# A change to a kernel

A Trainium2 kernel in raw Bass. Each change is traced through the code before it is run; then its result is given, and at the end why.

## The inputs

From the reference program:

~~~python
kernel_name = 'mk_gnn_ffn_d2_gnn_r16_5e4a3f'
~~~

The reference program's inputs, by name, type and shape:

~~~text
x: float32 [3125, 256]
src: int32 [53125]
dst: int32 [53125]
L0_gnn_Wl0: float32 [256, 512]
L0_gnn_bl0: float32 [512]
L0_gnn_Wr0: float32 [256, 512]
L0_gnn_gamma0: float32 [512]
L0_gnn_beta0: float32 [512]
L0_gnn_Wl1: float32 [512, 512]
L0_gnn_bl1: float32 [512]
L0_gnn_Wr1: float32 [512, 512]
L0_gnn_gamma1: float32 [512]
L0_gnn_beta1: float32 [512]
L0_gnn_Wl2: float32 [512, 256]
L0_gnn_bl2: float32 [256]
L0_gnn_Wr2: float32 [512, 256]
L0_gnn_gamma2: float32 [256]
L0_gnn_beta2: float32 [256]
L0_ffn_W_fx: float32 [256, 512]
L0_ffn_b_fx: float32 [512]
L0_ffn_W_x: float32 [256, 512]
L0_ffn_b_x: float32 [512]
L0_ffn_W_slice: float32 [64, 64]
L0_ffn_b_slice: float32 [64]
L0_ffn_W_q: float32 [64, 64]
L0_ffn_W_k: float32 [64, 64]
L0_ffn_W_v: float32 [64, 64]
L0_ffn_W_out: float32 [512, 256]
L0_ffn_b_out: float32 [256]
L0_ffn_temperature: float32 [1, 8, 1, 1]
L1_gnn_W1: float32 [256, 256]
L1_gnn_b1: float32 [256]
L1_gnn_W2: float32 [256, 256]
L1_gnn_b2: float32 [256]
L1_gnn_a: float32 [1]
L1_ffn_Wr: float32 [256, 8]
L1_ffn_br: float32 [8]
L1_ffn_ln_g: float32 [8, 256]
L1_ffn_ln_b: float32 [8, 256]
L1_ffn_W1: float32 [8, 256, 1024]
L1_ffn_b1: float32 [8, 1024]
L1_ffn_W2: float32 [8, 1024, 256]
L1_ffn_b2: float32 [8, 256]
~~~

## The kernel

This version passes the check below. Parts that the changes do not touch are left out, as marked.

~~~python
import concourse.bass as bass
from concourse import mybir
from contextlib import ExitStack, contextmanager
P = 128
N = 3125
EDGES = 53125
F = 256
HID = 512
T = -(-N // P)
TAIL = N - (T - 1) * P
BT = 5
NB = T // BT
BC = BT * P
TURNS = 3
XT = -(-TURNS * BT * BC // (2 * 256))
HB = BC // 2
LAST = N - (NB - 1) * BC - HB
NR = NB + 1
EC = -(-EDGES // P)
GQ = 8
GE = GQ * P
NG = EC // GQ
# ... lines 23 to 25 left out
LOOK = 4
# ... lines 27 to 32 left out
ASIZE = NB * P * AROW
# ... lines 34 to 56 left out
class Order:
    def __init__(self, eng, sem):
        self.eng, self.sem, self.base, self.n, self.turn, self.per = eng, sem, 0, 0, None, 0
    def mark(self, ins):
        ins.then_inc(self.sem, 1)
        self.n += 1
    def settle(self):
        if self.turn is None:
            self.eng.wait_ge(self.sem, self.base + self.n)
        else:
            self.eng.wait_ge(self.sem, self.turn * self.per + (self.base + self.n))
# ... lines 68 to 83 left out
def build(nc, x, src, dst, w, out):
    ctx = ExitStack()
    with ctx:
        def sb(name, shape, dt=fp32):
            return ctx.enter_context(nc.sbuf_tensor(name, shape, dt))
        def sem(name):
            return ctx.enter_context(nc.semaphore(name))
        def dram(name, shape, dt):
            return nc.dram_tensor(name, shape, dt, kind="Internal").ap()
        def runs(ap, **k):
            return ap.rearrange("p (a b) -> p a b", **k)
        at_flat = dram("at_counts", (ASIZE + GE * SPREAD, 1), fp16)
        odd_flat = dram("odd_counts", (ASIZE + GE * SPREAD, 1), fp16)
        ad_flat = dram("ad_counts", (ASIZE, 1), fp16)
        at = at_flat[0:ASIZE, :].rearrange("(b p r) a -> p b (r a)", b=NB, p=P)
        odd = odd_flat[0:ASIZE, :].rearrange("(b p r) a -> p b (r a)", b=NB, p=P)
        ad = ad_flat.rearrange("(b p r) a -> p b (r a)", b=NB, p=P)
        key_rows = dram("key_rows", (EC * P,), fp32)
# ... lines 102 to 107 left out
        xrows = sb("xrows", [P, T, F])
# ... lines 109 to 138 left out
        def halves(d):
            return (runs(h16[:, 0:T * d], a=T), runs(h16[:, T * d:2 * T * d], a=T))
# ... lines 141 to 145 left out
        turned_rows16 = xrows[:, :, :].rearrange("p t c -> p (t c)").bitcast(fp16)
        odd_chunk = [turned_rows16[:, k * BT * BC:(k + 1) * BT * BC] for k in range(2)]
        turned = [runs(turned_rows16[:, s * BT * BC:(s + 1) * BT * BC], a=BT) for s in range(TURNS)]
# ... lines 149 to 159 left out
        eweight = ring[:, 832:832 + 2 * GE - P]
        weight_ps = ps[:, 4:8, :].rearrange("p k c -> p (k c)")[:, 0:2 * GE - P]
        krow = ring[:, 2752:2752 + LOOK * GE].rearrange("p (a c) -> p a c", a=LOOK)
        ejunk = [late[:, q * GE // 2:(q + 1) * GE // 2].bitcast(fp16) for q in range(6)] + [
            ring[:, 6848 + q * GE // 2:6848 + (q + 1) * GE // 2].bitcast(fp16) for q in range(GQ - 6)]
# ... lines 165 to 183 left out
        stage_rows = runs(harena[:, 6432:6432 + T * F], a=T)
# ... lines 185 to 206 left out
        zrows, negrows = (runs(harena[:, T * (F + 2) // 2 + k * BT * F:T * (F + 2) // 2 + (k + 1) * BT * F], a=BT) for k in range(2))
        urows = runs(harena[:, 0:BT * F], a=BT)
        conv_halves = []
        for k in range(2):
            c0 = k * T * (2 * F + 2)
            conv_halves.append((runs(h16[:, c0:c0 + T * (F + 2)], a=T), runs(h16[:, c0 + T * (F + 2):c0 + T * (2 * F + 2)], a=T)))
# ... lines 213 to 219 left out
        zrows_of = {3: zrows, 1: runs(tarena[:, T * F:T * F + BT * F], a=BT)}
        negrows_of = {3: negrows, 1: runs(tarena[:, T * F + BT * F:T * F + 2 * BT * F], a=BT)}
        wroute = late[:, 600:600 + 2 * EXPERTS].rearrange("p (d e) -> p d e", d=2)
        broute = late[0:1, 616:616 + EXPERTS]
        evec_in = late[0:96, 640:640 + P]
        evec = late[:, 768:768 + 96]
        xn = runs(tarena[:, T * F:2 * T * F], a=T)
        hot_lane = runs(tarena[:, 0:2 * T * P], a=2 * T)
        hot_column = harena[:, 0:2 * T * 2 * SC].rearrange("p (j v c) -> p j v c", j=2 * T, v=2)
        w1e = [ring[:, s * 4096:s * 4096 + 2048].rearrange("p (d h) -> p d h", d=2) for s in range(2)]
        w2e = [ring[:, s * 4096 + 2048:(s + 1) * 4096].rearrange("p (k o) -> p k o", k=EK) for s in range(2)]
        hT = [harena[:, s * 2048:(s + 1) * 2048].rearrange("p (k n) -> p k n", k=EK) for s in range(2)]
        xin = [runs(harena[:, 4096 + s * CT * F:4096 + (s + 1) * CT * F], a=CT) for s in range(2)]
        xeT = [runs(harena[:, 5120 + s * 2 * CAP:5120 + (s + 1) * 2 * CAP], a=2) for s in range(2)]
        yrow = [runs(harena[:, 6170 + s * CT * F:6170 + (s + 1) * CT * F], a=CT) for s in range(2)]
        b2e = [harena[:, 7200 + s * F:7200 + (s + 1) * F] for s in range(2)]
        evc = [harena[:, 7712 + s * EV:7712 + (s + 1) * EV] for s in range(2)]
        ids = harena[0:1, 7760:7760 + CHUNKS].bitcast(i32)
        lgt = late[:, 1540:1540 + T * EXPERTS].rearrange("p (t e) -> p t e", t=T)
        pri, count, place, seg_start = (
            harena[:, 8000 + k * T * EXPERTS:8000 + (k + 1) * T * EXPERTS].rearrange("p (t e) -> p t e", t=T) for k in range(4))
        sel1, sel2, picked = (late[:, 1740 + k * T * EXPERTS:1740 + (k + 1) * T * EXPERTS].rearrange("p (t e) -> p t e", t=T) for k in range(3))
        top1, top2 = (late[:, 2340 + k * T:2340 + (k + 1) * T] for k in range(2))
        gates = late[:, 2390:2390 + 2 * T].rearrange("p (k t) -> p k t", k=2)
        rank = late[:, 2440:2440 + EXPERTS]
        pri_b = late[:, 2450:2450 + BT * EXPERTS].rearrange("p (t e) -> p t e", t=BT)
        first_b = late[:, 2490:2490 + BT]
        gate1, gate2 = gates[:, 0, :], gates[:, 1, :]
        slot_at = harena[:, 9760:9760 + 2 * T].rearrange("p (k t) -> p k t", k=2)
        slot_i, column_i = (harena[:, 9810 + k * 2 * T:9810 + (k + 1) * 2 * T].bitcast(i32) for k in range(2))
        slot_column = harena[:, 10360:10360 + 2 * T]
        slot_lane = harena[:, 10410:10410 + 2 * T]
        past = harena[:, 9920:9921]
        slot_node, slot_gate = (harena[:, 10464 + k * SC:10464 + (k + 1) * SC] for k in range(2))
        slot_pad = harena[:, 10464 + 2 * SC:10464 + 3 * SC]
        from_row, to_row = (harena[:, 10464 + k * SC:10464 + (k + 1) * SC].bitcast(i32) for k in (3, 4))
        const_i = harena[:, 10784:10784 + P].bitcast(i32)
        node_i = harena[:, 10912:10912 + T].bitcast(i32)
        trash_i = harena[:, 10944:10944 + SC].bitcast(i32)
        unit_i = late[:, 2500:2516].bitcast(i32).rearrange("p (k e) -> p k e", k=2)
        unit_n, unit_end, unit_start, unit_seg = (late[:, 2516 + k * 16:2532 + k * 16] for k in range(4))
        pair_end, pair_start = unit_end[:, 0:EXPERTS], unit_start[:, 0:EXPERTS]
        single_end, single_start = unit_end[:, EXPERTS:2 * EXPERTS], unit_start[:, EXPERTS:2 * EXPERTS]
        pair_limit, pair_base, single_shift, spilled = (late[:, 2580 + k * EXPERTS:2580 + (k + 1) * EXPERTS] for k in range(4))
        spill = late[:, 2612:2613]
        single_no_i = harena[0:1, 9928:9928 + SINGLES].bitcast(i32)
        single_no, single_past, single_half, single_far = (harena[0:1, 9936 + k * SINGLES:9936 + (k + 1) * SINGLES] for k in range(4))
        chunk_no_i = harena[0:1, 9968:9968 + CHUNKS].bitcast(i32)
        chunk_no, chunk_of = harena[0:1, 10000:10000 + CHUNKS], harena[0:1, 10032:10032 + CHUNKS]
        passed = harena[0:1, 10064:10064 + CHUNKS * EXPERTS].rearrange("p (c e) -> p c e", c=CHUNKS)
        of_single = passed.rearrange("p (g j) e -> p g j e", j=TURN)[:, :, TURN - 1, :]
        past_single = late[0:1, 2620:2620 + SINGLES * EXPERTS].rearrange("p (c e) -> p c e", c=SINGLES)
        consts_ready, filled, edges_in, x_in, zero_ready, zeroed = map(sem, (
# ... lines 273 to 279 stand in the diff
        chunk_used = [sem(f"chunk_used{q}") for q in range(NB)]
        w0_in, wr1_in, wl1_in, w2_in = map(sem, ("first_weights_in", "wr1_in", "wl1_in", "w2_in"))
        dve_order, pool_order = sem("dve_order"), sem("pool_order")
        ln_var, ln_std, bn_done = map(sem, ("ln_var", "ln_std", "bn_done"))
        sc_col, sc_row, sc_pow, sc_all, sc_ready = map(sem, ("scale_columns", "scale_across", "scale_power", "scale_spread", "scale_ready"))
        ad_turned = [sem(f"ad_turned{s}") for s in range(TURNS)]
        ad_out = [sem(f"ad_stored{s}") for s in range(TURNS)]
        def fresh(tag, *names):
            return [sem(f"{tag}_{n}") for n in names]
        ent = [fresh(f"in{l}", "rows", "hi", "lo", "tps", "tcopied", "rps", "rdone") for l in range(3)] + [fresh("in3", "rows", "lo", "tps")]
        agg = [fresh(f"agg{l}", "mean", "ops", "odone") for l in range(3)]
        deg, degdone = fresh("agg0", "deg", "degdone")
        first_summed, half_summed = sem("first_features_summed"), sem("first_half_of_last_block_summed")
        late_w = sem("late_weights_in")
        f_rows, f_tps, f_tcp, f_lg, f_sub, f_exp, f_sw, f_used, f_swc = fresh(
            "ffn", "rows", "transposed", "copied", "logits", "shifted", "exps", "weights", "weights_used", "weightsT_copied")
        f_pe, f_dve, f_act, f_bias, f_sum, f_rps, f_x = fresh("ffn", "pe", "dve", "act", "bias_added", "weights_summed", "out_rows", "x")
        conv = fresh("conv_entry", "rows", "transposed", "copied", "products", "hi", "lo")
        c_bank, c_ones, c_square, c_norm, c_sum, c_deg, c_hi, c_read, c_h, c_x = fresh(
            "conv", "bank_summed", "ones", "squares", "norms", "squares_summed", "degrees", "hi", "sums_read", "hidden", "x")
        r_rows, r_tps, r_tcp, r_lg, r_lgc = fresh("route", "rows", "transposed", "copied", "logits", "logits_copied")
        r_dve, r_pe, r_act, r_const, r_hot = fresh("route", "dve", "pe", "act", "numbers", "one_hots")
        e_xn, xn_stored, r_rank = fresh("expert", "rows", "rows_stored", "ranks")
        row_in = [sem(f"chunk_rows_in{s}") for s in range(2)]
        e_in = [sem(f"chunk_vectors_in{s}") for s in range(2)]
        w1_in = [sem(f"expert_W1_in{s}") for s in range(2)]
        w2e_in = [sem(f"expert_W2_in{s}") for s in range(2)]
        e_tps, e_xe, e_hps, e_gelu, e_yps, e_b, e_y = fresh("expert", "transposed", "inputs", "hidden", "gelus", "outputs", "biased", "rows_out")
        moe_stored, y_added, y_used, out_stored = fresh("moe", "stored", "rows_added", "rows_used", "out_stored")
        block = ctx.enter_context(nc.Block())
        def nodes(b):
# ... lines 311 to 316 stand in the diff
            return sc[:, 4:7] if k in (2, 4) else sc[:, 0:3]
        def two(ap):
            return ap.rearrange("p (h c) -> p h c", h=2)
        def three_stages(blocks, first, second, third, third_early=False):
            def turn(t, i):
                first(t, i)
                if third_early and (not isinstance(t, int) or t >= 2):
                    third(t - 2, (i - 2) % BT)
                if not isinstance(t, int) or t >= 1:
                    second(t - 1, (i - 1) % BT)
                if not third_early and (not isinstance(t, int) or t >= 2):
                    third(t - 2, (i - 2) % BT)
            for t in range(BT):
                turn(t, t)
            with blocks as b:
                for i in range(BT):
                    turn(b * BT + i, i)
            if third_early:
                third(T - 2, BT - 2)
            second(T - 1, BT - 1)
            if not third_early:
                third(T - 2, BT - 2)
            third(T - 1, BT - 1)
        def nothing(t, i):
            pass
        def before(i):
            return 2 if i >= 1 else 1
        def turn_out(k, i):
            return ps[:, i % 2, 0:F] if k == 0 else ps[:, 5, 0:F]
        def product_out(k, i):
            return ps[:, 2 + i % 2, 0:F] if k == 0 else ps[:, 6 + i % 2, 0:F]
        DIMS = [(2, 4), (4, 4), (4, 2)]
        PASSES = [1, 2, 1]
        FIRST = [0, NB, 3 * NB, 4 * NB]
        @block.sync
        def _(sp):
            sp.wait_ge(filled, 2)
            cut = (ER - 1) * RW
            for a, e in ((0, src), (1, dst)):
                for p0, p1 in ((0, 96), (96, ER - 1)):
                    sp.dma_start(eint[p0:p1, a, :], e[p0 * RW:p1 * RW].rearrange("(p c) -> p c", c=RW)).then_inc(edges_in, 16)
                sp.dma_start(eint[ER - 1:ER, a, 0:EDGES - cut], e[cut:EDGES].rearrange("(p c) -> p c", p=1)).then_inc(edges_in, 16)
            sp.dma_start(wx_in, w["L0_ffn_W_x"].rearrange("(d p) f -> p d f", p=P)).then_inc(fold_in, 16)
            sp.dma_start(wsl, w["L0_ffn_W_slice"]).then_inc(fold_in, 16)
            sp.dma_start(bxT, w["L0_ffn_b_x"].rearrange("(h c) -> c h", c=DH), allow_slow_non_contiguous=True).then_inc(fold_in, 16)
            sp.dma_start(temp_row, w["L0_ffn_temperature"].rearrange("a h b c -> a (h b c)")).then_inc(fold_in, 16)
            sp.dma_start(bsl_row, w["L0_ffn_b_slice"].rearrange("(a g) -> a g", a=1)).then_inc(fold_in, 16)
            sp.wait_ge(keys_dve, 1)
# ... lines 365 to 377 stand in the diff
                for q in range(NB):
                    sp.wait_ge(chunk_used[q], done)
                    sp.dma_start(chunk_flat[q], table[:, bass.ds(b, 1), q * BT * BC:(q + 1) * BT * BC].rearrange("p o e -> p (o e)")).then_inc(chunk_in[q], 16)
            def released(k, b):
                landed = sp.value_load(release[:, k, b:b + 1], min_val=GROUP, max_val=NG * GROUP)
                sp.nop(nofuse=True)
                sp.wait_ge((even_added, odd_added)[k], landed)
                sp.nop(nofuse=True)
            def load_even(n):
                b, q = n // NB, n % NB
                sp.wait_ge(chunk_used[q], b + 1)
                if n >= NB:
                    sp.wait_ge(sum_out[(n - NB) % 2], 16 * ((n - NB) // 2 + 1))
                sp.dma_start(chunk_flat[q], at[:, b, q * BT * BC:(q + 1) * BT * BC]).then_inc(chunk_in[q], 16)
            def load_odd(n):
                b, q = n // NB, n % NB
                if n >= 2:
                    sp.wait_ge(tables_summed, n - 1)
                sp.dma_start(odd_chunk[n % 2], odd[:, b, q * BT * BC:(q + 1) * BT * BC]).then_inc(odd_in[n % 2], 16)
            for b in range(NB - 1):
                released(0, b)
                released(1, b)
                for q in range(NB):
                    load_even(b * NB + q)
                    load_odd(b * NB + q)
            def half_of(table, q, h):
                return runs(table[:, NB - 1, q * BT * BC:(q + 1) * BT * BC], a=BT)[:, :, h * HB:(h + 1) * HB]
            def load_half_even(q, h):
                n = (NB - 1) * NB + q
                if h == 0:
                    sp.wait_ge(chunk_used[q], NB)
                    sp.wait_ge(sum_out[(n - NB) % 2], 16 * ((n - NB) // 2 + 1))
# ... lines 410 to 417 stand in the diff
                    load_half_even(q, h)
                released(1, NB - 1 + h)
                for q in range(NB):
                    load_half_odd(q, h)
            for k in range(2):
                sp.wait_ge(sum_out[k], 16 * len(range(k, NB * NB, 2)))
            for l in range(1, 3):
                with sp.Fori(0, NB) as b:
                    for k in range(PASSES[l]):
                        load_chunks(at, b, b * PASSES[l] + (FIRST[l] + k + 1))
            for s in range(TURNS):
                sp.wait_ge(ad_out[s], 16 * len(range(s, NB * NB, TURNS)))
            sp.dma_start(xrows[:, 0:XT, :], x[0:XT * P, :].rearrange("(t p) d -> p t d", p=P)).then_inc(x_in, 16)
            for c in range(4):
                with sp.Fori(0, NB) as b:
                    load_chunks(at if c % 2 == 0 else ad, b, b + (FIRST[3] + c * NB + 1))
            for q in range(NB):
                sp.wait_ge(chunk_used[q], FIRST[3] + 4 * NB + 1)
            sp.wait_ge(r_act, 2)
            for k0, k1, c0 in ((0, EK, 0), (EK, EK + 2, 64), (EK + 2, EV, 80)):
                sp.dma_start(evec_rows[:, :, k0:k1].rearrange("e p k -> p e k"),
                             evec[:, c0:c0 + EXPERTS * (k1 - k0)].rearrange("p (e k) -> p e k", e=EXPERTS), allow_slow_non_contiguous=True).then_inc(moe_stored, 16)
            sp.wait_ge(moe_stored, 16 * 3)
            sp.wait_ge(c_x, NB)
            sp.dma_start(x_sum[0:T * P, :].rearrange("(t p) d -> p t d", p=P), xrows[:, :, :]).then_inc(moe_stored, 16)
            sp.dma_start(x_sum[T * P:, :].rearrange("(t p) d -> p t d", p=P), xrows[:, 0:TR // P, :]).then_inc(moe_stored, 16)
            sp.wait_ge(r_dve, 2)
            def load_rows(c, s):
                e = bass.ds(sp.value_load(ids[:, bass.ds(c, 1)], min_val=0, max_val=EXPERTS - 1), 1)
                sp.dma_start(w1e[s], w["L1_ffn_W1"][e, :, :].rearrange("e (d p) h -> p (e d) h", p=P)).then_inc(w1_in[s], 16)
                sp.dma_start(evc[s], evec_rows[e, :, :].rearrange("e p k -> p (e k)")).then_inc(e_in[s], 16)
                return e
            def load_second(e, s):
                sp.dma_start(w2e[s], w["L1_ffn_W2"][e, :, :].rearrange("e (k p) o -> p (e k) o", p=P)).then_inc(w2e_in[s], 16)
                sp.dma_start(b2e[s], w["L1_ffn_b2"][e, :].rearrange("e o -> (e o)").partition_broadcast(P)).then_inc(w2e_in[s], 16)
            for s in range(2):
                load_second(load_rows(s, s), s)
            with sp.Fori(1, CHUNKS // 2) as g:
                for s in range(2):
                    sp.wait_ge(e_gelu, g * (2 * EK) + (s * EK - EK + 1))
                    sp.nop(nofuse=True)
                    e = load_rows(g * 2 + s, s)
                    sp.wait_ge(e_y, g * 2 + (s + 1))
                    sp.nop(nofuse=True)
                    load_second(e, s)
            sp.wait_ge(y_used, CHUNKS + 2)
            for b in range(0, NB, 2):
                r = slice(b * BC, min((b + 1) * BC, N))
                sp.dma_start(out[r, :], x_sum[r, :]).then_inc(out_stored, 16)
            sp.wait_ge(out_stored, 16 * NB)
        @block.gpsimd
        def _(pool):
# ... lines 470 to 478 left out
            o.mark(nc.gpsimd.memset(eweight, float(GE + 1)))
# ... lines 480 to 495 left out
            o.mark(nc.gpsimd.affine_select(out=eweight, in_=eweight, compare_op=ALU.is_gt, fill=1.0, base=GE - P,
                                           pattern=[[-1, 2 * GE - P]], channel_multiplier=1))
            o.settle()
            nc.gpsimd.tensor_copy(ident16[:, :], ident[:, :]).then_inc(consts_ready, 1)
            def add_group(g, table, added):
# ... lines 501 to 503 left out
                for c in range(g * GQ, (g + 1) * GQ):
                    nc.gpsimd.indirect_dma_start(
                        out=table, out_offset=bass.IndirectOffsetOnAxis(ap=eidx[:, c:c + 1], axis=0),
# ... lines 507 to 512 left out
            for g in range(0, NG, 2):
# ... lines 514 to 531 left out
            pool.dma_start(bout, w["L0_ffn_b_out"].partition_broadcast(P)).then_inc(late_w, 16)
            for k in range(2):
                pool.dma_start(wconv[k], w[f"L1_gnn_W{k + 1}"].rearrange("(d p) f -> p d f", p=P)).then_inc(late_w, 16)
                pool.dma_start(bconv[k], w[f"L1_gnn_b{k + 1}"].partition_broadcast(P)).then_inc(late_w, 16)
            pool.dma_start(slope, w["L1_gnn_a"].partition_broadcast(P)).then_inc(late_w, 16)
# ... lines 537 to 543 left out
            with pool.Fori(0, NB) as b:
                for i in range(BT):
                    r = bass.ds(b * BT + i, 1)
# ... lines 547 to 557 left out
            def gather_rows(c):
                for i in range(UNITS_OF[c]):
                    j = UNIT_AT[c] + i
                    nc.gpsimd.indirect_dma_start(out=xin[c % 2][:, i, :], out_offset=None, in_=xn_rows,
                                                 in_offset=bass.IndirectOffsetOnAxis(ap=from_row[:, j:j + 1], axis=0)).then_inc(row_in[c % 2], 16)
# ... lines 563 to 576 left out
            for c in range(CHUNKS):
                pool.wait_ge(e_y, c + 3)
                for i in range(UNITS_OF[c]):
                    j = UNIT_AT[c] + i
                    nc.gpsimd.indirect_dma_start(out=x_sum, out_offset=bass.IndirectOffsetOnAxis(ap=to_row[:, j:j + 1], axis=0),
# ... lines 582 to 588 left out
        def _(act):
# ... lines 590 to 600 left out
            for flat in (at_flat, odd_flat):
                act.dma_start(flat[ASIZE:ASIZE + GE * SPREAD, :].rearrange("(p n) a -> p (n a)", p=P), zeros16[:, 0:GE * SPREAD // P]).then_inc(zeroed, 16)
            clear(at, 0)
            clear(odd, 0)
# ... lines 605 to 609 left out
            for b in range(1, NB):
                act.wait_ge(zeroed, 32 * (b + 1))
                clear(at, b)
                clear(odd, b)
# ... lines 614 to 625 left out
            def half_nodes(b, h):
                return bass.ds(b * BC + h * HB, HB)
# ... lines 628 to 634 left out
            def half_done(l, b, h, c=HB):
                nfo = DIMS[l][1]
                rps, rdone = ent[l][5:7]
                for fo in range(nfo):
                    n = h * nfo + fo
                    wait(rps, b * (2 * nfo) + (n + 2))
                    nc.scalar.activation(tfeat[:, fo, bass.ds(b * BC + h * HB, c)], ps[:, 4 + n % 4, 0:c],
# ... lines 642 to 648 left out
            with act.Fori(0, NB) as b:
                for i in range(BT):
                    wait(rows, b * BT + (i + 1))
                    nc.scalar.activation(hh[:, bass.ds(b * BT + i, 1), :], urow[:, i:i + 1, :], ACT.Copy, scale=LN_SCALE).then_inc(hi, 1)
# ... lines 653 to 657 left out
            for n in range(NB * NB):
                b, q = n // NB, n % NB
                wait(tables_summed, n + 1 if b < NB - 1 else n + NB + 1)
# ... lines 661 to 682 left out
            for l in (1, 2):
# ... lines 684 to 688 left out
                def high_rows(b, tiles):
                    for i in tiles:
                        wait(tps, b * BT + (i + 2))
                        t = bass.ds(b * BT + i, 1)
# ... lines 693 to 737 left out
            def f_weights(t, i):
                wait(f_used, t + (BT + 1))
                nc.scalar.activation(tfeat[:, :, bass.ds(t * P, P)], ps[:, 2 + i % 2, :].rearrange("p (k c) -> p k c", k=4), ACT.Copy).then_inc(f_swc, 1)
# ... lines 741 to 753 left out
            def conv_high(t, i, k):
                wait(c_xps, t + (k * T + 1))
                nc.scalar.activation(conv_halves[0][0][:, bass.ds(t, 1), 0:F], product_out(k, i).unsqueeze(1), ACT.Copy, scale=scale_of(3 + k)[:, 0:1]).then_inc(c_high, 1)
# ... lines 757 to 762 left out
            def edge_high(c):
                wait(c_ones, 2)
                with act.Fori(0, NB) as b:
                    for i in range(BT):
                        wait(c_deg, b * BT + (c // 2 * T + i + 1))
                        nc.scalar.activation(conv_halves[1][0][:, bass.ds(b * BT + i, 1), 0:F], ps[:, i, 0:F].unsqueeze(1),
# ... lines 769 to 784 left out
            with act.Fori(0, NB) as b:
                blk = bass.ds(b * BT, BT)
# ... lines 787 to 792 left out
                act.dma_start(xn_rows[bass.ds(b * BC, BC), :].rearrange("(t p) d -> p t d", p=P), xn[:, blk, :]).then_inc(xn_stored, 16)
# ... lines 794 to 809 left out
        def _(dve):
# ... lines 811 to 840 left out
            o.mark(V.tensor_tensor(espare.rearrange("p (g q) -> p g q", q=GQ), etrash.unsqueeze(1).to_broadcast([P, NG, GQ]),
# ... lines 842 to 873 left out
            def row_stats(t):
                dve.nop(nofuse=True)
                r = bass.ds(t, 1)
                o.mark(V.bn_stats(ln_st[:, r, :].rearrange("p o s -> p (o s)"), xrows[:, r, :].rearrange("p o c -> p (o c)")))
            def layernorm_stats(k):
                o.settle()
                norm_variance(slice(0, T))
                dve.wait_ge(ln_std, k)
                step(V.reciprocal(ln_r[:, :], ln_s[:, :]))
            def normalized(dst_ap, t, rows=xrows):
                return V.tensor_scalar(dst_ap, rows[:, bass.ds(t, 1), :].rearrange("p o c -> p (o c)"), ln_mv[:, bass.ds(t, 1), 0], ln_r[:, bass.ds(t, 1)],
                                       ALU.subtract, ALU.mult)
            def half_scale(k, cols):
                V.tensor_reduce(scale_of(k)[:, 2:3], amax[:, 0:cols], AX.X, ALU.max).then_inc(sc_col, 1)
                scale_power(k)
                scale_back(k)
            def scale_power(k):
                dve.wait_ge(sc_row, k)
                step(V.tensor_reduce(sc1[:, 0:1], ps[0:1, 7, SCOL:SCOL + P], AX.X, ALU.max))
                step(V.tensor_scalar(sc1[:, 1:2], sc1[:, 0:1], 1e-30, None, ALU.max))
                V.tensor_scalar(sc1[:, 2:3].bitcast(i32), sc1[:, 1:2].bitcast(i32), 0x7F800000, None, ALU.bitwise_and).then_inc(sc_pow, 1)
            def scale_back(k):
                own = scale_of(k)
                dve.wait_ge(sc_all, k)
                step(V.tensor_scalar(own[:, 1:2], ps[:, 7, SCOL + P:SCOL + P + 1], 2.0 ** -13, None, ALU.mult))
                V.reciprocal(own[:, 0:1], own[:, 1:2]).then_inc(sc_ready, 1)
            def bn_bound(l):
                o.mark(V.scalar_tensor_tensor(out=amax[:, 0:4], in0=vec[l][:, 1, :], scalar=-1.0, in1=vec[l][:, 1, :], op0=ALU.mult, op1=ALU.max))
                o.mark(V.scalar_tensor_tensor(out=amax[:, 4:8], in0=vec[l][:, 2, :], scalar=-1.0, in1=vec[l][:, 2, :], op0=ALU.mult, op1=ALU.max))
                o.settle()
                step(V.scalar_tensor_tensor(out=amax[:, 0:4], in0=amax[:, 0:4], scalar=BN_BOUND, in1=amax[:, 4:8], op0=ALU.mult, op1=ALU.add))
            def block_releases():
                o.mark(V.tensor_copy(row_group, row_group_i))
                o.settle()
                step(V.scalar_tensor_tensor(out=eflt[:, 3, :], in0=eflt[:, 1, :], scalar=float((NB - 1) * BC + HB), in1=eflt[:, 3, :], op0=ALU.is_ge, op1=ALU.add))
                for b in range(NR):
                    o.mark(V.scalar_tensor_tensor(out=ejunk[0][0:ER, 0:RW].rearrange("p (a c) -> p a c", a=RQ), in0=eflt[:, 3, :].rearrange("p (a c) -> p a c", a=RQ),
                                                  scalar=float(b), in1=ones[0:ER, :].unsqueeze(1).to_broadcast([ER, RQ, P]), op0=ALU.is_equal, op1=ALU.mult,
                                                  accum_out=in_block[:, b:b + 1]))
                    o.settle()
                step(V.tensor_scalar(in_block, in_block, 0.5, None, ALU.is_ge))
                V.tensor_scalar(in_block, in_block, row_group, None, ALU.mult).then_inc(keys_dve, 1)
                dve.wait_ge(fold_pe, 5)
                V.tensor_reduce(last_group, ps[0:NR, 0, 0:ER], AX.X, ALU.max).then_inc(keys_dve, 1)
                dve.wait_ge(fold_pe, 6)
                groups, odd_groups = release[:, 2, :], release[:, 1, :]
                step(V.tensor_scalar(groups, ps[0:1, 0, P:P + NR], float(GE - RW), float(2 * GE), ALU.add, ALU.max))
                step(V.tensor_scalar(groups, groups, GE.bit_length() - 1, None, ALU.arith_shift_right))
                step(V.tensor_scalar(odd_groups, groups, 1, None, ALU.arith_shift_right))
                step(V.tensor_tensor(release[:, 0, :], groups, odd_groups, ALU.subtract))
                V.tensor_scalar(release[:, 0:2, :], release[:, 0:2, :], GROUP, None, ALU.mult).then_inc(keys_dve, 1)
# ... lines 925 to 931 stand in the diff
                                                     op0=ALU.is_equal, op1=ALU.mult, accum_out=ecount[:, s, q:q + 1])
                    ins.then_inc(compared, 1)
                    four = bass.ds(g, GQ)
                    dve.wait_ge(compared, i * LOOK + (ahead * LOOK + s + 1))
                    step(V.scalar_tensor_tensor(out=eshift[:, s, :], in0=ecount[:, s, :], scalar=float(GE + 1), in1=espare[:, four], op0=ALU.is_ge, op1=ALU.mult))
                    o.mark(V.tensor_scalar(evalue[:, four], ecount[:, s, :], float(GE), None, ALU.min))
                    V.tensor_tensor(eidx[:, four], eshift[:, s, :], ekey[:, four], ALU.add).then_inc(idx_ready, 1)
            edges_of(0, 0, range(0, 1))
            fold_weights()
            edges_of(0, 0, range(1, 2))
            fold_products()
            edges_of(0, 0, range(2, LOOK))
            edges_of(0, 1)
            dve.wait_ge(x_in, 32)
            with o.loop(T, 1) as t:
                row_stats(t)
            layernorm_stats(1)
            o.settle()
            block_releases()
            rows, hi, lo, tps, tcopied, rps, rdone = ent[0]
            hh, hl = halves(F)
            with o.loop_from(1, NB + 1, 2 * LOOK) as i:
                dve.wait_ge(tps, i)
                dve.wait_ge(hi, i * BT - (BT - 1))
                dve.wait_ge(lo, i * BT - (BT - 1))
                for k in range(BT):
                    normalized(urow[:, k, :], i * BT + (k - BT)).then_inc(rows, 1)
                edges_of(i, 1)
                for k in range(BT):
                    dve.wait_ge(hi, i * BT + (k + 2 - BT))
                    t = bass.ds(i * BT + (k - BT), 1)
                    V.scalar_tensor_tensor(out=hl[:, t, :], in0=urow[:, k:k + 1, :], scalar=LN_SCALE, in1=hh[:, t, :],
                                           op0=ALU.mult, op1=ALU.subtract).then_inc(lo, 1)
            with o.loop_from(NB + 2, NG // LOOK, 2 * LOOK) as i:
                edges_of(i, 0)
            for l in range(3):
                nfi, nfo = DIMS[l]
                np_ = PASSES[l]
                mean, ops, odone = agg[l]
                rdone = ent[l][6]
                dve.wait_ge(rdone, NB * 4 + 1 if l == 0 else NB * 2 * nfo + 4)
                inv = 1.0 / LN_SCALE if l == 0 else scale_of(l)[:, 1:2]
                def column_aggregate(fo):
                    o.settle()
                    o.mark(V.bn_aggr(bn_mv[:, fo, :], bn_st[:, fo, :, :].rearrange("p a s -> p (a s)")))
                def column_stats(b, fo, width):
                    dve.wait_ge(odone, b * nfo + (fo + 2))
                    for h in range(2):
                        c = HB if h == 0 else width
                        o.mark(V.bn_stats(bn_st[:, fo, bass.ds(b * 2 + h, 1), :].rearrange("p a s -> p (a s)"),
                                          tfeat[:, fo, bass.ds(b * BC + h * HB, c)]))
                def nothing_between(n):
                    pass
                def aggregated(b, width, between=nothing_between):
                    if l == 0:
                        dve.wait_ge(deg, b + 1)
                        d2 = two(deginv[:, nodes(b)])
                        step(V.tensor_scalar(d2, ps[:, 4:6, 0:HB], 1.0, None, ALU.max))
                        dve.nop(nofuse=True)
                        own = deginv[:, b * BC:min((b + 1) * BC, N)]
                        if b == NB - 1:
                            o.mark(V.memset(deginv[:, N:], 0.0))
                            o.settle()
                        V.reciprocal(own, own).then_inc(degdone, 1)
                        dve.wait_ge(degdone, b + 2)
                    if l < 2:
                        dve.wait_ge(ops, b * nfo + 1)
                    for k in range(np_):
                        for j in range(2):
                            if j == 0:
                                dve.wait_ge(first_summed, b * np_ + (FIRST[l] + k + 1))
                            else:
                                dve.wait_ge(chunk_used[NB - 1], b * np_ + (FIRST[l] + k + 2))
                            V.scalar_tensor_tensor(out=two(feat[:, 2 * k + j, :]), in0=ps[:, 2 * j:2 * j + 2, 0:HB], scalar=inv,
                                                   in1=two(deginv[:, nodes(b)]), op0=ALU.mult, op1=ALU.mult).then_inc(mean, 1)
                    between(0)
                    for fo in range(nfo):
                        if l < 2:
                            dve.wait_ge(ops, b * nfo + (fo + 2))
                            k = 4 + 2 * (fo % 2)
                            V.tensor_tensor(two(tfeat[:, fo, nodes(b)]), ps[:, k:k + 2, 0:HB], two(tfeat[:, fo, nodes(b)]), ALU.add).then_inc(odone, 1)
                        else:
                            dve.wait_ge(mean, b * 2 + (fo + 3))
                            V.tensor_tensor(tfeat[:, fo, nodes(b)], feat[:, fo, :], tfeat[:, fo, nodes(b)], ALU.add).then_inc(odone, 1)
                        if fo == 0:
                            between(1)
                        if fo >= 1:
                            column_stats(b, fo - 1, width)
                        if fo >= 2 and width != HB:
                            column_aggregate(fo - 2)
                    column_stats(b, nfo - 1, width)
                    between(2)
                def sum_tables(b, q):
                    n = b * NB + q
                    dve.wait_ge(chunk_in[q], 16 * (b + 1))
                    dve.wait_ge(odd_in[n % 2], 16 * (n // 2 + 1))
                    V.tensor_tensor(chunk_flat[q], chunk_flat[q], odd_chunk[n % 2], ALU.add).then_inc(tables_summed, 1)
# ... lines 1029 to 1037 stand in the diff
                    own = deginv[:, n0:n0 + c]
                    dve.wait_ge(deg, NB + h)
                    step(V.tensor_scalar(own, ps[:, 4 + h, 0:c], 1.0, None, ALU.max))
                    if h == 1:
                        o.mark(V.memset(deginv[:, N:], 0.0))
                        o.settle()
                    V.reciprocal(own, own).then_inc(degdone, 1)
                    dve.wait_ge(degdone, NB + 1 + h)
                    dve.wait_ge(ops, b * 4 + 1)
                    for j in range(2):
                        if h == 0:
                            dve.wait_ge(half_summed, j + 1)
                        elif j == 0:
                            dve.wait_ge(first_summed, NB)
                        else:
                            dve.wait_ge(chunk_used[NB - 1], NB + 1)
                        V.scalar_tensor_tensor(out=feat[:, j, h * HB:h * HB + c], in0=ps[:, 2 * j + h, 0:c], scalar=inv,
                                               in1=own, op0=ALU.mult, op1=ALU.mult).then_inc(mean, 1)
                    for fo in range(4):
                        mine = tfeat[:, fo, n0:n0 + c]
                        dve.wait_ge(ops, (b + h) * 4 + (fo + 2))
                        V.tensor_tensor(mine, ps[:, 4 + 2 * (fo % 2) + h, 0:c], mine, ALU.add).then_inc(odone, 1)
                        if fo >= 1:
                            half_stats(h, fo - 1)
                        if fo >= 2 and h == 1:
                            column_aggregate(fo - 2)
                    half_stats(h, 3)
                def half_stats(h, fo):
                    n0 = (NB - 1) * BC + h * HB
                    dve.wait_ge(odone, (NB - 1 + h) * 4 + (fo + 2))
                    o.mark(V.bn_stats(bn_st[:, fo, (NB - 1) * 2 + h, :], tfeat[:, fo, n0:n0 + half_width(h)]))
                if l == 0:
                    dve.wait_ge(w0_in, 16 * 11)
                    bn_bound(0)
                    half_scale(1, 4)
                    for q in range(NB):
                        sum_tables(0, q)
                    for b in range(NB - 1):
                        if b == NB - 2:
                            aggregated(b, HB)
                            break
                        for q in (0, 1):
                            sum_tables(b + 1, q)
                        def next_sums(n):
                            sum_tables(b + 1, 2 + n)
                        aggregated(b, HB, next_sums)
                elif l == 1:
                    aggregated(0, HB)
                    o.settle()
                    dve.wait_ge(w2_in, 32)
                    V.scalar_tensor_tensor(out=feat[:, :, :].rearrange("p a b -> p (a b)")[:, 0:1024], in0=wr[:, 1024:2048], scalar=1.0, in1=wr[:, 1024:2048],
# ... lines 1089 to 1117 left out
                if l == 0:
# ... lines 1119 to 1121 left out
                    with dve.Fori(0, NB) as b:
                        for i in range(BT):
                            dve.wait_ge(hi, b * BT + (i + 2))
                            t = bass.ds(b * BT + i, 1)
                            V.scalar_tensor_tensor(out=hl[:, t, :], in0=ps[:, i % 4:i % 4 + 1, :], scalar=scale_of(1)[:, 0:1], in1=hh[:, t, :],
                                                   op0=ALU.mult, op1=ALU.subtract).then_inc(lo, 1)
                elif l == 1:
# ... lines 1129 to 1131 left out
                    with dve.Fori(0, NB) as b:
                        for i in range(BT):
                            dve.wait_ge(hi, b * BT + (i + 2))
                            t = bass.ds(b * BT + i, 1)
                            V.scalar_tensor_tensor(out=hl[:, t, :], in0=ps[:, i % 4:i % 4 + 1, 0:F], scalar=scale_of(2)[:, 0:1], in1=hh[:, t, :],
                                                   op0=ALU.mult, op1=ALU.subtract).then_inc(lo, 1)
                else:
                    rows, lo, tps = ent[3]
                    dve.wait_ge(x_in, 48)
                    def add_gnn(t, i):
                        dve.wait_ge(tps, t + 2)
                        r = bass.ds(t, 1)
# ... lines 1144 to 1168 left out
            def f_softmax(t, i):
# ... lines 1170 to 1176 left out
                V.scalar_tensor_tensor(out=sweight[:, s, :].rearrange(H8, h=HEADS), in0=logit[:, s, :].rearrange(H8, h=HEADS),
                                       scalar=rowmask[:, bass.ds(t, 1)], in1=hrec[:, s, :].unsqueeze(2).to_broadcast([P, HEADS, G]),
# ... lines 1179 to 1244 left out
            def conv_low(t, i, k):
                hh, hl = conv_halves[0]
                dve.wait_ge(conv[4], t + (k * T + 1))
                V.scalar_tensor_tensor(out=hl[:, bass.ds(t, 1), :], in0=product_out(k, i).unsqueeze(1), scalar=scale_of(3 + k)[:, 0:1],
                                       in1=hh[:, bass.ds(t, 1), 0:F], op0=ALU.mult, op1=ALU.subtract).then_inc(conv[5], 1)
# ... lines 1250 to 1288 left out
            def edges_out(c):
                hh, hl = conv_halves[1]
                with o.loop(NB, BT) as b:
                    for i in range(BT):
# ... lines 1293 to 1296 left out
                        t = bass.ds(b * BT + i, 1)
# ... lines 1298 to 1313 left out
            def block_norm(b, rows, k):
                blk = bass.ds(b * BT, BT)
                dve.nop(nofuse=True)
                for i in range(BT):
                    t = bass.ds(b * BT + i, 1)
# ... lines 1319 to 1326 left out
            def take_logits(t0, n):
                here = lgt[:, bass.ds(t0, BT), :]
# ... lines 1329 to 1331 left out
            def router_picks(t0, n):
                blk = bass.ds(t0, BT)
# ... lines 1334 to 1344 left out
            def output_block(b):
                blk = bass.ds(b * BT, BT)
# ... lines 1347 to 1361 left out
                for i in range(BT):
                    o.mark(normalized(rows2[:, bass.ds(b * BT + i, 1), :].rearrange("p o c -> p (o c)"), b * BT + i))
                o.settle()
                block_norm(b, rows2, 1)
            def expert_inputs(b):
                for i in range(BT):
                    normalized(xn[:, bass.ds(b * BT + i, 1), 0:F].rearrange("p o c -> p (o c)"), b * BT + i, rows2).then_inc(e_xn, 1)
# ... lines 1369 to 1476 left out
            def chunk_out(c, s, unit, k):
# ... lines 1478 to 1482 left out
                V.tensor_tensor(rows, rows, slot_gate[:, bass.ds(unit, k)].unsqueeze(2).to_broadcast([P, k, F]), ALU.mult).then_inc(e_y, 1)
# ... lines 1484 to 1494 left out
        def _(pe):
# ... lines 1496 to 1572 left out
            def aggregate(l, b, k, width, last=HB, between=nothing_between):
# ... lines 1574 to 1577 left out
                for q in range(NB):
                    if l == 0:
                        pe.wait_ge(tables_summed, b * NB + (q + 1))
# ... lines 1581 to 1635 left out
            def aggregate_half(h):
# ... lines 1637 to 1641 left out
                for q in range(NB):
                    pe.wait_ge(tables_summed, b * NB + h * NB + (q + 1))
                    own = chunk[q][:, :, h * HB:h * HB + c]
                    for j in range(BT):
                        ins = M(ps[:, 4 + h, 0:c], ones16[:, :], own[:, j, :], start=(q + j == 0), stop=(q * BT + j == T - 1))
# ... lines 1647 to 1649 left out
                    for s, f in (sorted(order, key=lambda sf: sf[1]) if q in (0, NB - 1) else order):
# ... lines 1651 to 1653 left out
                        for part in (hh, hl):
                            ins = M(ps[:, 2 * f + h, 0:c], part[:, t, f * P:(f + 1) * P], own[:, s, :],
# ... lines 1656 to 1963 left out
~~~

## The check

Each version is built for the chip and then run in the instruction-level simulator with its race detector on. The run must end, and the outputs must be finite and agree with the reference within bounds. A version can fail by a data race, a semaphore race, a deadlock, NaN or inf, wrong values, a read of memory that it has not written, or a refusal by the build. The simulator fills memory that was never written with NaN and refuses most reads of bytes that still belong to an earlier tile. The race detector takes semaphore waits and drains, with what follows from them, as order. Queue order serves between TensorE's matmuls and transposes, except in the row-tile case below; on another engine it does not order a compute instruction's write after an earlier compute instruction's read, whatever the distance. It also counts as data races, when nothing orders them, two engines on one PSUM bank and 32-partition quadrant, reads included; two matmuls from different row tiles of one tiling mode into one bank and quadrant; and two Pool instructions in which different Q7 cores both read or both write the same 16 partitions, the cores being counted from each operand's start partition. A wait on an engine's compute instruction covers its earlier compute instructions. Most reads of SBUF or PSUM bytes last written under another tensor's name are refused, padding included.

## Change 1, to the kernel above

~~~diff
--- before.py
+++ after.py
@@ -273,7 +273,7 @@
             "consts_ready", "filled", "edges_in", "x_in", "zero_ready", "zeroed"))
         fold_in, fold_pe, fold_dve = map(sem, ("fold_in", "fold_pe", "fold_dve"))
         keys_dve, key_stored = map(sem, ("keys_dve", "key_stored"))
-        krow_in = [sem(f"krow_in{s}") for s in range(LOOK)]
+        piece_in = [sem(f"keys_or_last_piece_in{s}") for s in range(LOOK)]
         compared, idx_ready, even_added, odd_added, tables_summed = map(sem, ("compared", "idx_ready", "even_groups_added", "odd_groups_added", "tables_summed"))
         odd_in, sum_out = ([sem(f"{name}{k}") for k in range(2)] for name in ("odd_counts_in", "sums_stored"))
         chunk_in = [sem(f"chunk_in{q}") for q in range(NB)]
@@ -311,6 +311,11 @@
             return bass.ds(b * BC, BC)
         def half_width(h):
             return HB if h == 0 else LAST
+        odd_last = [runs(turned_rows16[:, 4800 + q * BT * HB:4800 + (q + 1) * BT * HB], a=BT) for q in range(NB)]
+        def last_in(q):
+            if q < LOOK:
+                return piece_in[q], 16 * (NG // LOOK + 1)
+            return odd_in[0], 16 * (-(-(NB * NB) // 2) + 1)
         def odd_half(m, h):
             return runs(odd_chunk[m % 2], a=BT)[:, :, h * HB:(h + 1) * HB]
         def scale_of(k):
@@ -365,13 +370,13 @@
             sp.dma_start(key_rows.rearrange("(p c) -> p c", c=RW), ekeyT).then_inc(key_stored, 16)
             sp.wait_ge(key_stored, 16)
             for s in range(LOOK):
-                sp.dma_start(krow[:, s, :], key_rows[s * GE:(s + 1) * GE].partition_broadcast(P)).then_inc(krow_in[s], 16)
+                sp.dma_start(krow[:, s, :], key_rows[s * GE:(s + 1) * GE].partition_broadcast(P)).then_inc(piece_in[s], 16)
             sp.dma_start(xrows[:, 0:T - 1, :], x[0:(T - 1) * P, :].rearrange("(t p) d -> p t d", p=P)).then_inc(x_in, 16)
             sp.dma_start(xrows[0:TAIL, T - 1, :], x[(T - 1) * P:N, :]).then_inc(x_in, 16)
             with sp.Fori(0, NG // LOOK - 1) as i:
                 for s in range(LOOK):
                     sp.wait_ge(compared, LOOK * i + (s + 1))
-                    sp.dma_start(krow[:, s, :], key_rows[bass.ds(i * (LOOK * GE) + (s + LOOK) * GE, GE)].partition_broadcast(P)).then_inc(krow_in[s], 16)
+                    sp.dma_start(krow[:, s, :], key_rows[bass.ds(i * (LOOK * GE) + (s + LOOK) * GE, GE)].partition_broadcast(P)).then_inc(piece_in[s], 16)
             sp.wait_ge(idx_ready, NG)
             sp.wait_ge(keys_dve, 5)
             def load_chunks(table, b, done):
@@ -410,8 +415,11 @@
                 sp.dma_start(chunk[q][:, :, h * HB:(h + 1) * HB], half_of(at, q, h)).then_inc(chunk_in[q], 16)
             def load_half_odd(q, h):
                 m = (NB - 1) * NB + h * NB + q
-                sp.wait_ge(tables_summed, m - 1)
-                sp.dma_start(odd_half(m, h), half_of(odd, q, h)).then_inc(odd_in[m % 2], 16)
+                if h == 0:
+                    sp.wait_ge(tables_summed, m - 1)
+                    sp.dma_start(odd_half(m, h), half_of(odd, q, h)).then_inc(odd_in[m % 2], 16)
+                else:
+                    sp.dma_start(odd_last[q], half_of(odd, q, h)).then_inc(last_in(q)[0], 16)
             for h in range(2):
                 released(0, NB - 1 + h)
                 for q in range(NB):
@@ -925,7 +933,7 @@
                 dve.wait_ge(keys_dve, 5)
             def edges_of(i, ahead, groups=range(LOOK)):
                 for s in groups:
-                    dve.wait_ge(krow_in[s], i * 16 + (16 * ahead + 16))
+                    dve.wait_ge(piece_in[s], i * 16 + (16 * ahead + 16))
                     g = i * (LOOK * GQ) + (ahead * LOOK + s) * GQ
                     for q in range(GQ):
                         ins = V.scalar_tensor_tensor(out=ejunk[q], in0=krow[:, s, :], scalar=ekey[:, bass.ds(g + q, 1)], in1=weight_ps[:, GE - P - q * P:2 * GE - P - q * P],
@@ -1029,9 +1037,12 @@
                 def sum_half(q, h):
                     m = (NB - 1) * NB + h * NB + q
                     dve.wait_ge(chunk_in[q], 16 * (NB + h))
-                    dve.wait_ge(odd_in[m % 2], 16 * (m // 2 + 1))
+                    if h == 0:
+                        dve.wait_ge(odd_in[m % 2], 16 * (m // 2 + 1))
+                    else:
+                        dve.wait_ge(*last_in(q))
                     own = chunk[q][:, :, h * HB:(h + 1) * HB]
-                    V.tensor_tensor(own, own, odd_half(m, h), ALU.add).then_inc(tables_summed, 1)
+                    V.tensor_tensor(own, own, odd_half(m, h) if h == 0 else odd_last[q], ALU.add).then_inc(tables_summed, 1)
                 def aggregated_half(h):
                     b, c = NB - 1, half_width(h)
                     n0 = b * BC + h * HB
~~~

### Trace

1. Hunks in order.
- Semaphore list: `krow_in[s]` becomes `piece_in[s]`, still `LOOK` = 4 semaphores.
- New `odd_last[q]`, five fp16 views of `xrows` memory from column 4800, and new `last_in(q)`, a (semaphore, value) pair.
- sync, key loads: the name changes in two places.
- sync, `load_half_odd`: for `h == 1` the destination is `odd_last[q]`, the semaphore is `last_in(q)[0]`, and `sp.wait_ge(tables_summed, m - 1)` is gone.
- vector, `edges_of`: the name changes.
- vector, `sum_half`: for `h == 1` it waits on `last_in(q)` and reads `odd_last[q]`.

2. Constants. N = 3125, T = 25, BT = NB = 5, BC = 640, HB = 320, LAST = 3125 - 2560 - 320 = 245, NG = 416/8 = 52, NG // LOOK = 13, and XT = ceil(9600/512) = 19. `turned_rows16` has 25*256*2 = 12800 fp16 columns. `odd_last[q]` covers 4800+1600q to 6400+1600q, so the last one ends at 12800, exactly the tensor's end. The shape is [P, 5, 320], which matches `half_of(odd, q, 1)` and `own`. Start bytes are multiples of 3200, so alignment is legal, and a DMA into SBUF or a two-input vector add from SBUF is legal. There is no out-of-bounds access.

3. Do the `piece_in` counts agree? Each `piece_in[s]` gets one increment of 16 from the first loads, then `sp.Fori(0, NG // LOOK - 1)` gives 12 more: 16*13 = 208. The last `edges_of` (i = 12, ahead 0) waits for 12*16+16 = 208. The new load raises it to 224, and `last_in` returns 16*(13+1) = 224. Can the new increment meet the old 208 wait? `sp.wait_ge(idx_ready, NG)` stands before every table load, and the 52nd `idx_ready` follows all vector waits on `piece_in` in `edges_of`. This reuse is ordered and closes.

4. Does `odd_in[0]` count right for q = 4? The even loads are n = 0, 2, ..., 18 and m = 20, 22, 24, which is 13 loads, 208. The second-half load makes 224, and `last_in(4)` gives 16*(13+1) = 224. The arithmetic is right. The order between loads is a separate question, taken in step 7.

5. Does `odd_last` overlap `odd_chunk`? `odd_chunk[1]` is columns 3200 to 6400. Its first-half view takes 3200+640j to 3520+640j: j = 3 gives 5120..5440 and j = 4 gives 5760..6080. `odd_last[0]` is 4800..6400, so it contains both ranges. For `h == 0`, `odd_half(m, 0)` uses `odd_chunk[1]` at m = 21 (q = 1) and m = 23 (q = 3). The question is what orders the DMA into `odd_last[0]` after the m = 23 load and the read of it.

6. The sync queue traced by hand.
- `load_half_odd(3, 0)`: m = 23, waits `tables_summed` >= 22, writes `odd_chunk[1]` and increments `odd_in[1]`.
- `load_half_odd(4, 0)`: m = 24, waits `tables_summed` >= 23, writes `odd_chunk[0]`.
- h = 1: `released(0, 5)`, then five `load_half_even(q, 1)`. The waits printed there stand under `if h == 0`, and the line after them is the DMA, so for h = 1 none of them runs.
- `released(1, 5)`, then `load_half_odd(0, 1)`, which issues into `odd_last[0]` at once.

The sum at m = 23 is the 24th increment of `tables_summed`, since m counts from 0. The highest value sync has waited for is 23, which covers m = 0..22. Before the change, m = 25 waited for 24, exactly this read. Now `V.tensor_tensor(own, own, odd_half(23, 0), ALU.add)` and the load that fed it are both unordered with the write of `odd_last[0]`. Could `released` supply the order? It waits for `even_added` or `odd_added`, which come from the Pool scatter groups. Vector issues every edge index before its first sum, so the printed flow makes those groups depend on indices and not on sums. Part of `add_group` is left out, and nothing printed links it to `tables_summed`. Sharing the sync queue does not help either: the Trainium skill's page on DMA bandwidth and descriptors says two DMAs through one engine or queue are not ordered, and only the full completion semaphore shows that data landed. The suspicion stands: an SBUF data race on columns 5120..5440 and 5760..6080, write against read and write against write.

7. The `odd_in[0]` order. m = 24 raises it from 192 to 208, and `load_half_odd(4, 1)` adds 16 more with no wait on `tables_summed` >= 25 between them. `sum_half(4, 0)` waits for 16*(24//2+1) = 208. Completions of the later DMA can fill part of that count; the same skill page warns about two in-flight DMAs that share a semaphore. This is a semaphore race as well, but its second load is issued four DMAs after the one in step 6.

8. Columns 6400..12800 before use. `xrows` is read by `row_stats` and by `normalized` for the first entry. Those `normalized` calls precede later `edges_of` calls on vector, so the `idx_ready` wait at 52 orders them before the odd loads. No early read conflicts there.

9. The same columns afterwards. `turned` ends at 9600, and the reload is `xrows[:, 0:XT, :]`, rows 0..18, fp16 columns 0..9728. The later vector wait is `dve.wait_ge(x_in, 48)`, that is the two first loads plus this one. Rows 19..24 therefore appear to be kept from the start. `odd_last[3]` (9600..11200) and `odd_last[4]` (11200..12800) overwrite them with counts. The body of `add_gnn` is left out, but `xrows` is later stored to `x_sum` whole. Damaged rows would reach the output as wrong values at the end of the run.

10. `turned[2]` (6400..9600) now overlaps `odd_last[1]`, `odd_last[2]`. The lines that order its first write are left out, so nothing is concluded there.

11. Weighing. The step 6 race needs no particular timing, because no wait connects the 24th sum with the `odd_last[0]` load. It arises at the first second-half odd load. The step 7 semaphore race comes with the fifth such load, and the wrong values of step 9 would show only at the end. The forecast is a data race between the DMA into `odd_last[0]` and the m = 23 use of `odd_chunk[1]`.

Verdict before the run: it fails with a data race (chance of passing: 3 in 100).

### Result

The version failed with a data race.

~~~text
RaceCondition: Single-core race (core 0)
WRITE(xrows) without proper synchronization with prior op READ(xrows) which is DVE instruction #794, but this WRITE is only synchronized with DVE instructions through #793. The current op is SDMA packets on HWDGE queue of SP (qSPDynamicHW) engines 0,1,2,3,4,5,6,7,8,9,10,11,12,13,14,15 (#121 on engine 0).
Prior Instruction I-5874 : DVE TensorTensor wait:S[odd_counts_in1]>=192 out=[dt.float16@ring_set+9600:[[16384, 128], [640, 5], [1, 320]]] in=[dt.float16@ring_set+9600:[[16384, 128], [640, 5], [1, 320]], dt.float16@xrows_set+3200:[[12800, 128], [640, 5], [1, 320]]] op=AluOpType.add  update:S[tables_summed]++1
Current Instruction I-385 :  SP DMACopy out=[dt.float16@xrows_set+4800:[[12800, 128], [320, 5], [1, 320]]] in=[dt.float16@odd_counts_set+8192320:[[16000, 128], [640, 5], [1, 320]]] queue=qSPDynamicHW mode=Copy oob_is_err=True cce_op=AluOpType.bypass single_packet=False ant_dge_precooked=True  update:S[keys_or_last_piece_in0]+=16
~~~

## Trying a fix

Step 6 found it: WRITE I-385 fills odd_last[0] at xrows_set+4800; READ DVE #794, I-5874, is the m = 23 sum from +3200, while sync covers only #793. Disjoint pieces below column 9600 cure this and step 9; the fifth waits for 25 sums, curing step 7.

~~~diff
--- before.py
+++ after.py
@@ -312,5 +312,7 @@
         def half_width(h):
             return HB if h == 0 else LAST
-        odd_last = [runs(turned_rows16[:, 4800 + q * BT * HB:4800 + (q + 1) * BT * HB], a=BT) for q in range(NB)]
+        odd_last = [runs(odd_chunk[k], a=BT)[:, :, HB:BC] for k in range(2)]
+        odd_last += [runs(turned_rows16[:, 2 * BT * BC + k * BT * HB:2 * BT * BC + (k + 1) * BT * HB], a=BT) for k in range(2)]
+        odd_last.append(runs(odd_chunk[0], a=BT)[:, :, 0:HB])
         def last_in(q):
             if q < LOOK:
@@ -420,4 +422,6 @@
                     sp.dma_start(odd_half(m, h), half_of(odd, q, h)).then_inc(odd_in[m % 2], 16)
                 else:
+                    if q >= LOOK:
+                        sp.wait_ge(tables_summed, NB * NB)
                     sp.dma_start(odd_last[q], half_of(odd, q, h)).then_inc(last_in(q)[0], 16)
             for h in range(2):
~~~

Pieces 0 and 1 use the second halves of odd_chunk, last read by sums 19 and 20; pieces 2 and 3 fill 6400..9600; piece 4 reuses a first half after 25 sums. All loads precede the second-half sums, so no new cycle appears. Columns from 9600 stay intact. The remaining risk is the left-out first write of turned[2], likely ordered after every sum, as turned[0] and turned[1] already had to be. Chance of passing: 87 in 100.

The patched version passed the check.

The pass confirms that the new places and the one wait satisfy the check; it was not run on a chip. The patch cures the fault but gives up the fifth load's freedom from the sums. No run tested the two hunks apart. "All loads precede the second-half sums" is false: sum m = 25 may run before the fifth load; the truth is that, in the lines shown, none of the last block's half loads waits for a second-half sum. The order of `turned[2]` was a guess at left-out lines.

## Why change 1 failed

The deciding rule is the check's: a DMA write must be ordered after every earlier read of its bytes by an engine, through semaphore waits, drains or what follows from them. Before the change the load at m = 25 waited for 24 sums, which covered the sum at m = 23, and each later second-half load waited for one more.

A chip could be harmed: the overview skill page says that engines synchronise only through semaphores, so a count could be overwritten before it is read. How often is not run.

The trace in hindsight. The forecast was right. Step 6 decided it, and the message names exactly its write and read.

The result settles the doubt whether `released` orders the pair: it does not. Step 10 rested on left-out lines, and steps 6 and 9 partly did.

Step 7's shared `odd_in[0]` was not run alone, so whether the detector would report it stays open; the patched version orders it with the wait for `NB * NB`. Step 9's loss of rows in tiles 19 to 24 was not run either and is likely. The patched version lacks it, since its pieces end at column 9600, inside the reloaded 9728.

To carry over. When staging buffers are moved onto new column ranges and a wait is dropped, intersect each new range with every strided view still in use, and compare the last count the issuing queue waited for with the increment of the last reader. If that count is too low, another chain of waits has to order the pair.
